# FFN cluster-hit bookkeeping, first-unit softmax placement and the ordering of the kernel's tail

A Trainium2 kernel in Tile, reviewed for correctness before it was run.

## The reference

~~~python
import numpy as np
import jax
import jax.numpy as jnp
def _softmax(x, axis=-1):
    return jax.nn.softmax(x, axis=axis)
def _gelu(x):
    return jax.nn.gelu(x, approximate=True)
def _silu(x):
    return jax.nn.silu(x)
def _sigmoid(x):
    return jax.nn.sigmoid(x)
def _layernorm(x, axis=-1, eps=1e-05):
    m = jnp.mean(x, axis=axis, keepdims=True)
    v = jnp.var(x, axis=axis, keepdims=True)
    return (x - m) / jnp.sqrt(v + eps)
def _scatter_add(tgt, idx, src, axis=0):
    return tgt.at[idx].add(src)
def _segment_sum(src, seg, n):
    return jax.ops.segment_sum(src, seg, n)
kernel_name = 'mk_seq_preln_d1_jaxref_r8_61decb'
def setup_inputs(seed: int=0):
    np.random.seed(seed)
    _w = jnp.asarray
    def _L0_attn_setup():
        import jax, jax.numpy as jnp
        import numpy as np
        import math
        NH, NKV, D = (32, 8, 128)
        def _alibi_slopes(n):
            cp2 = 2 ** math.floor(math.log2(n))
            base = 2.0 ** (-8.0 / cp2)
            slopes = base ** np.arange(1, cp2 + 1, dtype=np.float32)
            if cp2 != n:
                extra_base = 2.0 ** (-4.0 / cp2)
                extra = extra_base ** np.arange(1, 1 + 2 * (n - cp2), 2, dtype=np.float32)
                slopes = np.concatenate([slopes, extra])
            return slopes.astype(np.float32)
        key = jax.random.key(seed)
        k1, k2, k3 = jax.random.split(key, 3)
        B, S, H = (4, 128, 512)
        qkv_out = NH * D + 2 * NKV * D
        return {'hidden_states': jax.random.normal(k1, (B, S, H), jnp.float32) * 0.02, 'w_qkv': jax.random.normal(k2, (H, qkv_out), jnp.float32) * 0.02, 'w_o': jax.random.normal(k3, (NH * D, H), jnp.float32) * 0.02}
    _L0_attn_in = _L0_attn_setup()
    def _L0_ffn_setup():
        import jax, jax.numpy as jnp
        import numpy as np
        IN_F = 512
        OUT_F = 512
        N_CLUSTERS = 64
        THRESHOLD = 0.01
        TEMPERATURE = 0.1
        BATCH, SEQ = (4, 256)
        key = jax.random.key(seed)
        k1, k2, k3, k4, k5 = jax.random.split(key, 5)
        s = 1.0 / np.sqrt(IN_F)
        return {'input': jax.random.normal(k1, (BATCH, SEQ, IN_F), dtype=jnp.float32), 'weight': jax.random.normal(k2, (OUT_F, IN_F), dtype=jnp.float32) * s, 'bias': jax.random.uniform(k3, (OUT_F,), dtype=jnp.float32, minval=-s, maxval=s), 'centroids': jax.random.normal(k4, (N_CLUSTERS, IN_F), dtype=jnp.float32) * s, 'assignments': jax.random.randint(k5, (OUT_F,), 0, N_CLUSTERS, dtype=jnp.int32)}
    _L0_ffn_in = _L0_ffn_setup()
    _d = {'L0_attn_hidden_states': _L0_attn_in['hidden_states'], 'L0_attn_w_qkv': _L0_attn_in['w_qkv'], 'L0_attn_w_o': _L0_attn_in['w_o'], 'L0_ffn_weight': _L0_ffn_in['weight'], 'L0_ffn_bias': _L0_ffn_in['bias'], 'L0_ffn_centroids': _L0_ffn_in['centroids'], 'L0_ffn_assignments': _L0_ffn_in['assignments']}
    _x0 = _d['L0_attn_hidden_states']
    _d['L0_attn_hidden_states'] = jax.random.normal(jax.random.fold_in(jax.random.key(seed), 1), (8, 256, 512), dtype=_x0.dtype)
    del _x0
    return _d
def reference(L0_attn_hidden_states, L0_attn_w_qkv, L0_attn_w_o, L0_ffn_weight, L0_ffn_bias, L0_ffn_centroids, L0_ffn_assignments):
    def _L0_attn_ref(hidden_states, w_qkv, w_o):
        import jax, jax.numpy as jnp
        import numpy as np
        import math
        NH, NKV, D = (32, 8, 128)
        def _alibi_slopes(n):
            cp2 = 2 ** math.floor(math.log2(n))
            base = 2.0 ** (-8.0 / cp2)
            slopes = base ** np.arange(1, cp2 + 1, dtype=np.float32)
            if cp2 != n:
                extra_base = 2.0 ** (-4.0 / cp2)
                extra = extra_base ** np.arange(1, 1 + 2 * (n - cp2), 2, dtype=np.float32)
                slopes = np.concatenate([slopes, extra])
            return slopes.astype(np.float32)
        B, S, H = hidden_states.shape
        G = NH // NKV
        scale = D ** (-0.5)
        qkv = hidden_states @ w_qkv
        q = qkv[..., :NH * D].reshape(B, S, NKV, G, D)
        k = qkv[..., NH * D:NH * D + NKV * D].reshape(B, S, NKV, D)
        v = qkv[..., NH * D + NKV * D:].reshape(B, S, NKV, D)
        scores = jnp.einsum('bqhgd,bkhd->bhgqk', q, k) * scale
        slopes = jnp.asarray(_alibi_slopes(NH)).reshape(NKV, G)
        pos = jnp.arange(S)
        rel = pos[:, None] - pos[None, :]
        sqrt_dist = jnp.sqrt(jnp.maximum(rel, 0).astype(jnp.float32))
        bias = -slopes[:, :, None, None] * sqrt_dist
        bias = jnp.where(rel[None, None] >= 0, bias, -jnp.inf)
        attn = jax.nn.softmax(scores + bias[None], axis=-1)
        out = jnp.einsum('bhgqk,bkhd->bqhgd', attn, v).reshape(B, S, NH * D)
        return out @ w_o
    def _L0_ffn_ref(input, weight, bias, centroids, assignments):
        import jax, jax.numpy as jnp
        import numpy as np
        IN_F = 512
        OUT_F = 512
        N_CLUSTERS = 64
        THRESHOLD = 0.01
        TEMPERATURE = 0.1
        BATCH, SEQ = (4, 256)
        shape = input.shape
        x = input.reshape(-1, shape[-1])
        dots = jax.nn.softmax(x @ centroids.T / TEMPERATURE, axis=-1)
        hits = dots > THRESHOLD
        query_sel = jnp.any(hits, axis=1)
        cluster_sel = jnp.any(hits, axis=0)
        row_sel = cluster_sel[assignments]
        dense = x @ weight.T + bias
        out = jnp.where(query_sel[:, None] & row_sel[None, :], dense, jnp.zeros((), dense.dtype))
        return out.reshape(*shape[:-1], -1)
    x = L0_attn_hidden_states
    x = x + _L0_attn_ref(_layernorm(x, axis=-1), L0_attn_w_qkv, L0_attn_w_o)
    x = x + _L0_ffn_ref(_layernorm(x, axis=-1), L0_ffn_weight, L0_ffn_bias, L0_ffn_centroids, L0_ffn_assignments)
    return x
_drawn_inputs = setup_inputs
def setup_inputs(seed=0):
    import zlib
    import numpy as np
    out = dict(_drawn_inputs(seed))
    spreads = {}
    factors = {'L0_ffn_bias': 3.354}
    for name, (base, spread) in spreads.items():
        noise = np.random.default_rng([zlib.crc32(name.encode()), seed]).standard_normal(out[name].shape)
        drawn = base * np.exp(spread * noise) if base else spread * noise
        out[name] = jnp.asarray(drawn.astype(out[name].dtype))
    for name, factor in factors.items():
        out[name] = (out[name] * factor).astype(out[name].dtype)
    return out
~~~

## The kernel before

This version passed the check below.

~~~python
import math
from contextlib import ExitStack
import numpy as np
import concourse.bass as bass
import concourse.bacc as bacc
import concourse.tile as tile
from concourse import mybir
from concourse.bass import ts
from concourse.bass_utils import run_bass_kernel_spmd
from concourse.masks import make_identity
from concourse._compat import with_exitstack
F32 = mybir.dt.float32
I32 = mybir.dt.int32
AF = mybir.ActivationFunctionType
ALU = mybir.AluOpType
AX = mybir.AxisListType
PSUM = bass.MemoryType.PSUM
B, S, H = 8, 256, 512
NH, NKV, D = 32, 8, 128
G = NH // NKV
NCL = 64
P = 128
NC_H = H // P
PT_TOK = 2 * S
NPAIR = B // 2
TPP = PT_TOK // P
NT = B * S // P
EPS = 1e-5
THRESHOLD = 0.01
TEMPERATURE = 0.1
MASKED = 3.0e38
X2_BUFS = 8
def alibi_slopes(n):
    base = 2.0 ** (-8.0 / n)
    return [float(s) for s in base ** np.arange(1, n + 1, dtype=np.float32)]
def sqrt_distances():
    k = np.arange(P)[:, None]
    q = np.arange(S)[None, :]
    d = np.where(q >= k, np.sqrt(np.maximum(q - k, 0).astype(np.float32)), np.float32(MASKED))
    return np.ascontiguousarray(d.astype(np.float32))
@with_exitstack
def block_kernel(
    ctx: ExitStack,
    tc: tile.TileContext,
    x: bass.AP,
    w_qkv: bass.AP,
    w_o: bass.AP,
    w_ffn_t: bass.AP,
    ffn_bias: bass.AP,
    centroids_t: bass.AP,
    assignments: bass.AP,
    dist: bass.AP,
    out: bass.AP,
):
    nc = tc.nc
    xf = x.flatten_outer_dims()
    of = out.flatten_outer_dims()
    slopes = alibi_slopes(NH)
    ctx.enter_context(tc.manual_schedule())
    const = ctx.enter_context(tc.tile_pool(name="const", bufs=1))
    wpool = ctx.enter_context(tc.tile_pool(name="w", bufs=1))
    work = ctx.enter_context(tc.tile_pool(name="work", bufs=1))
    small = ctx.enter_context(tc.tile_pool(name="small", bufs=4))
    dram = ctx.enter_context(tc.tile_pool(name="dram", bufs=4, space=bass.MemoryType.DRAM))
    p_acc = ctx.enter_context(tc.tile_pool(name="p_acc", bufs=3, space=PSUM))
    p_long = ctx.enter_context(tc.tile_pool(name="p_long", bufs=1, space=PSUM))
    p_sc = ctx.enter_context(tc.tile_pool(name="p_sc", bufs=2, space=PSUM))
    p_tp = ctx.enter_context(tc.tile_pool(name="p_tp", bufs=1, space=PSUM))
    x2_hbm = [dram.tile([PT_TOK, H], F32, tag=f"x2_hbm{p}", name=f"x2_hbm{p}", bufs=1) for p in range(NPAIR - 2)]
    y_hbm = [dram.tile([PT_TOK, H], F32, tag=f"y_hbm{p}", name=f"y_hbm{p}", bufs=1) for p in range(NPAIR - 2)]
    alibi_hbm = [dram.tile([P, G * S], F32, tag=f"al_hbm{kv}", name=f"al_hbm{kv}", bufs=1) for kv in range(NKV)]
    sub = ALU.subtract
    gp, ve = nc.gpsimd.tensor_tensor, nc.vector.tensor_tensor
    def a_side(raw, s1, s2, s4):
        return dict(A11=raw[0], A12=raw[1], A21=raw[2], A22=raw[3], S1=s1, S2=s2, S3=raw[2], S4=s4)
    def b_side(raw, t1, t2, t4):
        return dict(B11=raw[0], B12=raw[1], B21=raw[2], B22=raw[3], T1=t1, T2=t2, T3=raw[1], T4=t4)
    def a_sums(tt, a, which="S1 S2 S3 S4"):
        for s in which.split():
            if callable(a[s]):
                a[s] = a[s]()
            if s == "S1":
                tt(a["S1"], a["A21"], a["A22"], ALU.add)
            elif s == "S2":
                tt(a["S2"], a["S1"], a["A11"], sub)
            elif s == "S3":
                tt(a["S3"], a["A11"], a["A21"], sub)
            else:
                tt(a["S4"], a["A12"], a["S2"], sub)
    def b_sums(tt, b, which="T1 T2 T3 T4"):
        for s in which.split():
            if callable(b[s]):
                b[s] = b[s]()
            if s == "T1":
                tt(b["T1"], b["B12"], b["B11"], sub)
            elif s == "T2":
                tt(b["T2"], b["B22"], b["T1"], sub)
            elif s == "T3":
                tt(b["T3"], b["B22"], b["B12"], sub)
            else:
                tt(b["T4"], b["B21"], b["T2"], sub)
    FACTORS = {1: ("A11", "B11"), 2: ("A12", "B21"), 3: ("S4", "B22"), 4: ("A22", "T4"),
               5: ("S1", "T1"), 6: ("S2", "T2"), 7: ("S3", "T3")}
    def strassen(name, tag, a, b, pairs, c, n):
        ps = {}
        def product(i, bank, first):
            mms = pairs(a[FACTORS[i][0]], b[FACTORS[i][1]])
            for j, (cols, lhsT, rhs) in enumerate(mms):
                nc.tensor.matmul(bank[:, cols], lhsT=lhsT, rhs=rhs, start=first and j == 0,
                                 stop=j == len(mms) - 1, skip_group_check=True)
        def like(bank, x):
            return bank[:, :n] if len(x.shape) == 2 else bank[:, :n].rearrange("p (e t) -> p e t", e=x.shape[1])
        def step(i):
            if i in (1, "5p") or i == 5 and 5 not in ps:
                at = 1 if i == 1 else 5
                pool, t = (p_long, tag) if i == 1 else (p_acc, "acc")
                ps[at] = pool.tile([P, 512], F32, tag=t, name=f"ps_{name}{'ac'[at == 5]}")
                if at == 5:
                    product(5, ps[5], True)
            if i in (1, 6, 7, 4):
                product(i, ps[1], i == 1)
                x = c[{1: 0, 6: 1, 7: 3, 4: 2}[i]]
                nc.scalar.copy(x, like(ps[1], x))
            elif i == 2:
                bank = p_acc.tile([P, 512], F32, tag="acc", name=f"ps_{name}b")
                product(2, bank, True)
                nc.vector.tensor_add(c[0], c[0], like(bank, c[0]))
            elif i == 5:
                nc.vector.tensor_add(c[3], c[3], like(ps[5], c[3]))
            elif i == 3:
                product(3, ps[5], False)
                nc.vector.tensor_add(c[1], c[1], like(ps[5], c[1]))
        return step
    x2 = {}
    def load_x2(t):
        x2[t] = work.tile([P, H], F32, tag="x2", name=f"x2_{t}", bufs=X2_BUFS)
        nc.sync.dma_start(x2[t], xf[ts(t, P), :])
    xn_sb = {}
    wv, wk, wq, wo = {}, {}, {}, {}
    HH = H // 2
    def load_wv(p, half, behind=None):
        w = wpool.tile([P, NC_H, 512], F32, tag="wv", name="wv")
        if behind is not None:
            nc.gpsimd.tensor_copy(w[:, 0, :1], behind[:, 0, :1])
        nc.sync.dma_start(
            w, w_qkv[:, (NH + NKV) * D + half * 512 : (NH + NKV) * D + (half + 1) * 512]
            .rearrange("(c p) n -> p c n", p=P))
        wv[p, half] = [w[:, 2 * k : 2 * k + 2, ts(m, HH)] for m in range(2) for k in range(2)]
    def load_w_ffn():
        w = wpool.tile([P, NC_H, H + NCL], F32, tag="wv", name="w_ffn")
        nc.sync.dma_start(w[:, :, :H], w_ffn_t.rearrange("(c p) n -> p c n", p=P))
        nc.sync.dma_start(w[:, :, H:], centroids_t.rearrange("(c p) n -> p c n", p=P))
        return w
    def load_wk(p, j):
        w = wpool.tile([P, NC_H, 2 * D], F32, tag="wk", name="wk")
        nc.sync.dma_start(
            w, w_qkv[:, (NH + 2 * j) * D : (NH + 2 * j + 2) * D].rearrange("(c p) n -> p c n", p=P))
        wk[p, j] = [w[:, 2 * k : 2 * k + 2, ts(m, D)] for m in range(2) for k in range(2)]
    def sum_weights(tt, blocks, at, n, which="S1 S2 S3 S4"):
        s = wpool.tile([P, 3, 2, n], F32, tag="e_t", name="e_t")
        blocks[at] = a_side(blocks[at], *(s[:, j] for j in range(3)))
        a_sums(tt, blocks[at], which)
    def load_wq(g):
        kv = g % NKV
        w = wpool.tile([P, NC_H, G * D], F32, tag="wq", name="wq", bufs=2)
        nc.sync.dma_start(
            w, w_qkv[:, kv * G * D : (kv + 1) * G * D].rearrange("(c p) n -> p c n", p=P))
        v = w.rearrange("p (k c) (e m d) -> p k c e m d", k=2, e=2, m=2)
        s = [lambda n=n, b=b: wpool.tile([P, 2, 2, D], F32, tag=f"wq_{n}", name=f"wq_{n}", bufs=b)
             for n, b in (("s1", 2), ("s2", 1), ("s4", 1))]
        wq[g] = a_side([v[:, k, :, :, m, :] for m in range(2) for k in range(2)], *s)
    def load_wo(g):
        kv = g % NKV
        w = wpool.tile([P, 2, 2, 2, HH], F32, tag="wo", name="wo", bufs=2)
        nc.sync.dma_start(
            w.rearrange("p e k n c -> p (e k) (n c)"),
            w_o[kv * G * D : (kv + 1) * G * D, :].rearrange("(h p) n -> p h n", p=P))
        t = [lambda n=n, b=b: wpool.tile([P, 2, HH], F32, tag=f"wo_{n}", name=f"wo_{n}", bufs=b)
             for n, b in (("t1", 2), ("t2", 1), ("t4", 1))]
        wo[g] = b_side([w[:, :, k, n, :] for k in range(2) for n in range(2)], *t)
    for i in range(TPP):
        load_x2(i)
    load_wk(0, 0)
    load_wq(0)
    eps = const.tile([P, 1], F32, name="eps")
    nc.gpsimd.memset(eps, EPS)
    ones = const.tile([P, P], F32, name="ones")
    nc.gpsimd.memset(ones, 1.0)
    ident = const.tile([P, P], F32, name="ident")
    make_identity(nc, ident)
    dist_sb = const.tile([P, S], F32, name="dist_sb")
    nc.gpsimd.dma_start(dist_sb, dist)
    hits_any = const.tile([P, NCL], F32, name="hits_any")
    nc.vector.memset(hits_any, 0.0)
    bias_bc = const.tile([P, H], F32, name="bias_bc")
    def norm_stats(*tiles):
        n = len(tiles)
        mv = small.tile([P, 2, 2], F32, tag="mv", name="mv", bufs=2)[:, :n]
        for j, t in enumerate(tiles):
            stats = small.tile([P, 6], F32, tag="stats", name=f"stats_{t}")
            nc.vector.bn_stats(stats, x2[t])
            nc.vector.bn_aggr(mv[:, j], stats)
        return mv, tiles
    def norm_root(found):
        mv, tiles = found
        rstd = small.tile([P, 2], F32, tag="rstd", name="rstd", bufs=2)[:, : len(tiles)]
        nc.scalar.activation(rstd, mv[:, :, 1], AF.Sqrt, bias=eps)
        return mv, tiles, rstd
    def norm_scale(found):
        mv, tiles, rstd = found
        nc.vector.reciprocal(rstd, rstd)
        shift = small.tile([P, 2], F32, tag="shift", name="shift", bufs=2)[:, : len(tiles)]
        nc.vector.scalar_tensor_tensor(shift, mv[:, :, 0], -1.0, rstd, ALU.mult, ALU.mult)
        return tiles, rstd, shift
    def norm_write(found, tags=("xn", "xn"), by_vector=False):
        tiles, rstd, shift = found
        for j, t in enumerate(tiles):
            xn = xn_sb[t] = work.tile([P, H], F32, tag=tags[j], name=f"xn_{t}", bufs=2)
            if by_vector:
                nc.vector.tensor_scalar(xn, x2[t], rstd[:, j : j + 1], shift[:, j : j + 1], ALU.mult, ALU.add)
                continue
            nc.scalar.activation(xn, x2[t], AF.Identity, bias=shift[:, j : j + 1], scale=rstd[:, j : j + 1])
    def normalise(found, tags=("xn", "xn")):
        norm_write(norm_scale(norm_root(found)), tags)
    def transpose_into(dst, xn, t, tp=None, copy=nc.scalar.copy):
        if tp is None:
            tp = p_tp.tile([P, 512], F32, tag="tp", name=f"tpx_{t}")
        for c in range(NC_H):
            nc.tensor.transpose(tp[:, ts(c, P)], xn[:, ts(c, P)], ident)
        copy(dst, tp.rearrange("p (c q) -> p c q", c=NC_H))
    xT = {}
    xB = {}
    def norm_tile(p, i, **kw):
        if i == 0:
            xT[p] = work.tile([P, NC_H, PT_TOK], F32, tag="xT", name="xT", bufs=2)
        t = p * TPP + i
        transpose_into(xT[p][:, :, ts(i, P)], xn_sb[t], t, **kw)
    def sum_x(p, which):
        if p in xB:
            b_sums(ve, xB[p], which)
            return
        s = work.tile([P, 3, 2, S], F32, tag="xT_t", name="xT_t")
        xB[p] = b_side([xT[p][:, 2 * k : 2 * k + 2, ts(n, S)] for k in range(2) for n in range(2)],
                       *(s[:, j] for j in range(3)))
        b_sums(ve, xB[p], which)
    kT_sb, qT_sb, v_sb = {}, {}, {}
    def project_v(p, half, i):
        if i == 0:
            v_sb[p, half] = work.tile([P, TPP, 512], F32, tag="v", name="v", bufs=2)
        v = v_sb[p, half]
        return strassen("v", "aw", wv[p, half], xB[p],
                        lambda w, x: [(slice(0, HH), x[:, c, ts(i, P)], w[:, c, :]) for c in range(2)],
                        [v[:, n * 2 + i, ts(m, HH)] for m in range(2) for n in range(2)], HH)
    def project_k(p, j):
        kT = kT_sb[p, j] = work.tile([P, 2, PT_TOK], F32, tag="kT", name="kT", bufs=2)
        return strassen("k", "aw", wk[p, j], xB[p],
                        lambda w, x: [(slice(0, S), w[:, c, :], x[:, c, :]) for c in range(2)],
                        [kT[:, m, ts(n, S)] for m in range(2) for n in range(2)], S)
    def project_q(g):
        qT = qT_sb[g] = work.tile([P, G, PT_TOK], F32, tag="qT", name="qT", bufs=2)
        v = qT.rearrange("p (e m) t -> p e m t", m=2)
        return strassen("q", "aq", wq[g], xB[g // NKV],
                        lambda w, x: [(ts(e, S), w[:, c, e, :], x[:, c, :]) for e in range(2) for c in range(2)],
                        [v[:, :, m, ts(n, S)] for m in range(2) for n in range(2)], 512)
    bias_sb = {}
    def alibi_bias(g):
        p, kv = divmod(g, NKV)
        t = bias_sb[g] = work.tile([P, G, S], F32, tag="alibi", name="alibi", bufs=2)
        if p == 0:
            for h in range(G):
                nc.gpsimd.tensor_scalar(t[:, h, :], dist_sb, -slopes[kv * G + h], None, ALU.mult)
            nc.sync.dma_start(alibi_hbm[kv], t.rearrange("p h q -> p (h q)"))
        else:
            nc.sync.dma_start(t.rearrange("p h q -> p (h q)"), alibi_hbm[kv])
    K0, K1 = G * S, G * P
    J0, J1 = K0 // 32, K1 // 32
    s_sb, inv_sb, bc_sb = {}, {}, {}
    def scores(u, i):
        g, bb = divmod(u, 2)
        qT, kT = qT_sb[g], kT_sb[g // NKV, g % NKV // 2][:, g % 2, :]
        t0 = bb * S
        bias = bias_sb[g]
        if i == 0:
            s_sb[u] = work.tile([P, K0 + K1], F32, tag="s", name="s", bufs=3)
        s = s_sb[u]
        sc = p_sc.tile([P, 512], F32, tag="sc", name="sc")
        if i < 2:
            hh = 2 * i
            nc.tensor.matmul(sc, lhsT=kT[:, t0 : t0 + P], rhs=qT[:, hh : hh + 2, t0 : t0 + S],
                             start=True, stop=True)
            nc.vector.scalar_tensor_tensor(
                s[:, hh * S : (hh + 2) * S], sc, D ** -0.5,
                bias[:, hh : hh + 2, :].rearrange("p h q -> p (h q)"), ALU.mult, ALU.add)
        else:
            nc.tensor.matmul(sc, lhsT=kT[:, t0 + P : t0 + S], rhs=qT[:, :, t0 + P : t0 + S],
                             start=True, stop=True)
            nc.vector.scalar_tensor_tensor(
                s[:, K0:].rearrange("p (h q) -> p h q", h=G), sc.rearrange("p (h q) -> p h q", h=G),
                D ** -0.5, bias[:, :, :P], ALU.mult, ALU.add)
    def over_keys(s, r, which, op):
        a, b = which * J0, 2 * J0 + which * J1
        first, second = r[:, a : a + J0], r[:, b : b + J1]
        nc.vector.tensor_reduce(first, s[:, :K0].rearrange("p (j q) -> p j q", q=32), AX.X, op, apply_transpose=True)
        nc.vector.tensor_reduce(second, s[:, K0:].rearrange("p (j q) -> p j q", q=32), AX.X, op, apply_transpose=True)
        late = first.rearrange("p (h i) -> p h i", h=G)[:, :, 4:8]
        nc.vector.tensor_tensor(late, late, second.rearrange("p (h i) -> p h i", h=G), op)
    def over_quadrants(u, r, has_max, has_sum):
        lo, hi = (0 if has_max else J0), (2 * J0 if has_sum else J0)
        tp = p_tp.tile([P, 512], F32, tag="tp", name="tp_r")
        nc.tensor.transpose(tp[:hi, :P], r[:, :hi], ident)
        row = small.tile([2 * J0, 32], F32, tag="row", name="row", bufs=2)
        for on, a, op in ((has_max, 0, ALU.max), (has_sum, J0, ALU.add)):
            if on:
                nc.vector.tensor_reduce(row[a : a + J0], tp[a : a + J0, :P].rearrange("j (c q) -> j q c", q=32),
                                        AX.X, op)
        if has_sum:
            nc.vector.reciprocal(row[J0:], row[J0:])
        hbm = dram.tile([2 * J0, 32], F32, tag="row_hbm", name="row_hbm")
        nc.sync.dma_start(hbm[lo:hi], row[lo:hi])
        for on, i in ((has_max, 0), (has_sum, 1)):
            if on:
                if i == 0 or u == 0:
                    bc_sb[u] = work.tile([P, 2, G, S], F32, tag="bc", name="bc")
                to = bc_sb[min(u, NU - 1)][:, i if u < NU else 0]
                if i == 1:
                    inv_sb[u - 1] = to
                nc.sync.dma_start(to.rearrange("p h q -> p (h q)"),
                                  hbm[ts(i, J0)].rearrange("j q -> (j q)").partition_broadcast(P))
    def subtract_max(u, i):
        s, mx = s_sb[u], bc_sb[u][:, 0]
        if i == 0:
            k0 = s[:, :K0].rearrange("p (h q) -> p h q", h=G)
            gp(k0, k0, mx, sub)
        else:
            k1 = s[:, K0:].rearrange("p (h q) -> p h q", h=G)
            ve(k1, k1, mx[:, :, P:], sub)
    o_sb = {}
    def attend(u, e):
        g, bb = divmod(u, 2)
        p, kv = divmod(g, NKV)
        v = v_sb[p, kv // 4]
        vc = ts(kv % 4, D)
        i0 = bb * 2
        pT, inv = s_sb[u], inv_sb[u]
        if e == 0:
            oT = work.tile([P, 2, 2, 2, P], F32, tag="oT", name="oT")
            o_s = work.tile([P, 3, 2, P], F32, tag="o_s", name="o_s")
            o_sb[u] = oT, a_side([oT[:, :, k, m, :] for m in range(2) for k in range(2)],
                                 *(o_s[:, j] for j in range(3)))
        oT = o_sb[u][0]
        hh = 2 * e
        av = p_acc.tile([P, 512], F32, tag="acc", name="av")
        av3 = av.rearrange("p (h q) -> p h q", h=2)
        nc.tensor.matmul(av, lhsT=v[:, i0, vc], rhs=pT[:, hh * S : (hh + 2) * S], start=True, stop=False)
        nc.tensor.matmul(av3[:, :, P:S], lhsT=v[:, i0 + 1, vc],
                         rhs=pT[:, K0 + hh * P : K0 + (hh + 2) * P].rearrange("p (h q) -> p h q", h=2),
                         start=False, stop=True)
        ve(oT[:, e].rearrange("p k m q -> p k (m q)"), av3, inv[:, hh : hh + 2, :], ALU.mult)
    late_adds = []
    def project_out(u):
        direct = u == NU - 1
        g, bb = divmod(u, 2)
        a, b = o_sb[u][1], wo[g]
        t = g // NKV * TPP + bb * 2
        c11, c12, c21, c22 = (x2[t + m][:, ts(n, HH)] for m in range(2) for n in range(2))
        snap = None if direct else work.tile([P, 3, HH], F32, tag="snap", name="snap")
        ps = {}
        def product(i, bank, first):
            x, y = a[FACTORS[i][0]], b[FACTORS[i][1]]
            for e in range(2):
                nc.tensor.matmul(bank[:, :HH], lhsT=x[:, e, :], rhs=y[:, e, :], start=first and e == 0,
                                 stop=e == 1, skip_group_check=True)
        def step(i):
            if i in (1, 6, 7, 4):
                if i == 1:
                    ps[1] = p_long.tile([P, 512], F32, tag="aw", name="ps_oa")
                product(i, ps[1], i == 1)
                if i == 4:
                    nc.vector.tensor_add(c21, c21, ps[1][:, :HH])
                else:
                    j, c = {1: (0, c11), 6: (1, c12), 7: (2, c22)}[i]
                    if direct:
                        nc.vector.tensor_add(c, c, ps[1][:, :HH])
                        return
                    nc.scalar.copy(snap[:, j], ps[1][:, :HH])
                    late_adds.append((c, snap[:, j]))
            elif i == 2:
                bank = p_acc.tile([P, 512], F32, tag="acc", name="ps_ob")
                product(2, bank, True)
                nc.vector.tensor_add(c11, c11, bank[:, :HH])
            else:
                if i == 5:
                    ps[5] = p_acc.tile([P, 512], F32, tag="acc", name="ps_oc")
                product(i, ps[5], i == 5)
                c = c22 if i == 5 else c12
                nc.vector.tensor_add(c, c, ps[5][:, :HH])
        return step
    def flush_adds():
        for c, s in late_adds:
            gp(c, c, s, ALU.add)
        late_adds.clear()
    y_sb, xnT_sb, stores = {}, {}, []
    def ffn_transpose(t, tag="xnT", **kw):
        xnT_sb[t] = work.tile([P, NC_H, P], F32, tag=tag, name=f"xnT_{tag}")
        transpose_into(xnT_sb[t], xn_sb[t], t, **kw)
    ffn_sb = {}
    SPLIT = (1, 2, 3)
    def ffn_product(t, w, at, n, bank, chunks=range(NC_H)):
        for c in chunks:
            nc.tensor.matmul(bank[:, :n], lhsT=xnT_sb[t][:, c, :], rhs=w[:, c, at : at + n],
                             start=c == 0, stop=c == NC_H - 1)
    def ffn_logits_product(t, w_ffn, pool=p_sc, tag="sc"):
        lg = pool.tile([P, 512], F32, tag=tag, name="lg")
        ffn_product(t, w_ffn, H, NCL, lg)
        ffn_sb[t] = lg[:, :NCL]
    def ffn_dense(t, w_ffn, chunks=range(NC_H), pool=p_acc, tag="acc"):
        if 0 in chunks:
            y_sb[t] = [pool.tile([P, 512], F32, tag=tag, name="ps_f")]
        ffn_product(t, w_ffn, 0, H, y_sb[t][0], chunks)
    def ffn_second(t, w_ffn):
        second = p_sc.tile([P, 512], F32, tag="sc", name="ps_lg")
        ffn_product(t, w_ffn, HH, HH + NCL, second)
        ffn_sb[t] = second[:, HH : HH + NCL]
        y_sb[t] = [None, second[:, :HH]]
    def ffn_first(t, w_ffn):
        first = p_acc.tile([P, 512], F32, tag="acc", name="ps_f")
        ffn_product(t, w_ffn, 0, HH, first)
        y_sb[t][0] = first[:, :HH]
    def ffn_max(t):
        lg = ffn_sb[t]
        nmax = small.tile([P, 1], F32, tag="cmax", name="cmax")
        nc.vector.tensor_reduce(nmax, lg, AX.X, ALU.max, negate=True)
        nc.vector.tensor_scalar(nmax, nmax, 1.0 / TEMPERATURE, None, ALU.mult)
        ffn_sb[t] = lg, nmax
    def ffn_exp(t, e=None):
        lg, nmax = ffn_sb[t]
        if e is None:
            e = small.tile([P, NCL], F32, tag="e", name="e", bufs=3)
        esum = small.tile([P, 1], F32, tag="esum", name="esum")
        nc.scalar.activation(e, lg, AF.Exp, bias=nmax, scale=1.0 / TEMPERATURE, accum_out=esum)
        ffn_sb[t] = e, esum
    def ffn_bias_add(t, y=None):
        if y is None:
            y = work.tile([P, H], F32, tag="y", name="y", bufs=2)
        n = H // len(y_sb[t])
        for h, ps in enumerate(y_sb[t]):
            nc.vector.tensor_add(y[:, ts(h, n)], ps, bias_bc[:, ts(h, n)])
        y_sb[t] = y
    def ffn_hits(t):
        e, esum = ffn_sb[t]
        nc.vector.reciprocal(esum, esum)
        nc.vector.tensor_scalar(e, e, esum, THRESHOLD, ALU.mult, ALU.is_gt)
        nc.vector.tensor_tensor(hits_any, hits_any, e, ALU.max)
    def ffn_qsel(t):
        qsel = small.tile([P, 1], F32, tag="qsel", name="qsel")
        nc.vector.tensor_reduce(qsel, ffn_sb[t][0], AX.X, ALU.max)
        ffn_sb[t] = qsel
    def ffn_end(t):
        p, i = divmod(t, TPP)
        y, qsel = y_sb[t], ffn_sb[t]
        if t in SPLIT:
            nc.vector.tensor_scalar(y, y, qsel, None, ALU.mult)
        else:
            nc.vector.scalar_tensor_tensor(y, y, qsel, x2[t], ALU.mult, ALU.add)
        if p < NPAIR - 2:
            stores.append((y_hbm[p][ts(i, P), :], y))
            stores.append((x2_hbm[p][ts(i, P), :], x2[t]))
    NG = NPAIR * NKV
    NU = 2 * NG
    SPP = 2 * NKV
    onehot = const.tile([NCL, H], F32, name="onehot")
    def load_assignments():
        asg = work.tile([NCL, H], I32, tag="y", name="asg", bufs=2)
        nc.sync.dma_start(asg, assignments.partition_broadcast(NCL))
        return asg
    def onehot_of_columns(asg):
        wrap = work.tile([NCL, H], F32, tag="y", name="wrap", bufs=2)
        nc.vector.tensor_copy(onehot, asg)
        nc.vector.tensor_scalar(wrap, onehot, 0.0, float(NCL), ALU.is_lt, ALU.mult)
        nc.vector.tensor_add(onehot, onehot, wrap)
        nc.vector.tensor_scalar(onehot, onehot, 0.0, float(NCL - 1), ALU.max, ALU.min)
        cid_i = const.tile([NCL, 1], I32, name="cid_i")
        nc.gpsimd.iota(cid_i, pattern=[[0, 1]], base=0, channel_multiplier=1)
        cid = const.tile([NCL, 1], F32, name="cid")
        nc.vector.tensor_copy(cid, cid_i)
        nc.vector.tensor_scalar(onehot, onehot, cid, None, ALU.is_equal)
    warm = small.tile([P, 1], F32, tag="qsel", name="warm")
    nc.scalar.activation(warm, eps, AF.Sqrt)
    tp1 = p_sc.tile([P, 512], F32, tag="sc", name="tpx_1")
    tp2 = p_sc.tile([P, 512], F32, tag="sc", name="tpx_2")
    for i in range(14):
        nc.tensor.matmul(tp1[:, :P], lhsT=ones, rhs=ones, start=True, stop=True)
    found0 = norm_root(norm_stats(0))
    found1 = norm_root(norm_stats(1))
    norm_write(norm_scale(found0))
    norm_write(norm_scale(found1), by_vector=True)
    found23 = norm_stats(2, 3)
    norm_tile(0, 0)
    sum_x(0, "")
    norm_tile(0, 1, tp=tp1)
    norm_write(norm_scale(norm_root(found23)), tags=("y", "y"))
    alibi_bias(0)
    sum_weights(gp, wk, (0, 0), D, "S1")
    load_wv(0, 0, wk[0, 0]["S1"])
    a_sums(gp, wk[0, 0], "S2 S3 S4")
    a_sums(gp, wq[0], "S1 S2")
    load_wq(1)
    load_wo(0)
    nc.sync.dma_start(bias_bc, ffn_bias.partition_broadcast(P))
    k, q = project_k(0, 0), project_q(0)
    k(1), k(2)
    norm_tile(0, 2, tp=tp2, copy=nc.vector.tensor_copy)
    norm_tile(0, 3)
    sum_x(0, "T1 T2")
    a_sums(gp, wq[0], "S3 S4")
    q(1), q(2)
    sum_x(0, "T3 T4")
    k("5p"), q(6), k(6), q(7), k(7), k(5), q(4), k(4)
    q_first = q
    a_sums(gp, wq[1], "S1 S2 S3")
    w_ffn = None
    y_late = None
    back = []
    last = NT - TPP
    first_late = last - TPP
    found = None
    for u in range(NU + 2):
        g, bb = divmod(u, 2)
        p, kv = divmod(g, NKV)
        slot = u % SPP
        own, old, out_ = u < NU, 0 < u <= NU, u >= 2
        more_q, more_p = own and g + 1 < NG, own and p + 1 < NPAIR
        r = small.tile([P, 2 * (J0 + J1)], F32, tag="r", name="r", bufs=2) if own or old else None
        nothing = lambda i: None
        if own:
            scores(u, 0)
            scores(u, 1)
        flush_adds()
        if bb == 0 and g >= 1:
            b_sums(gp, wo[g - 1], "T2 T4")
        if 1 < u < NU:
            subtract_max(u - 1, 0)
        e, qq = nothing, nothing
        if own and u > 0 and slot in (0, 1, 8, 9):
            e = project_v(p, slot // 8, bb)
        elif own and slot in (3, 7, 11):
            e = project_k(p, (slot + 1) // 4)
        elif more_p and slot == 15:
            e = project_k(p + 1, 0)
        if more_q:
            if bb == 0:
                q = project_q(g + 1)
            qq = q
        ww = {}
        def w(*steps):
            for i in steps:
                if out_:
                    if i == 1:
                        ww[0] = project_out(u - 2)
                    ww[0](i)
        t_ffn = None
        if own and 3 <= slot < 7 and 0 < p < NPAIR - 1:
            t_ffn = (p - 1) * TPP + slot - 3
        if u >= NU - 2:
            t_ffn = first_late + u - (NU - 2)
        def f(part):
            if t_ffn is not None:
                if part == 0:
                    ffn_transpose(t_ffn)
                elif part == 1:
                    ffn_second(t_ffn, w_ffn)
                elif part == 1.5:
                    ffn_first(t_ffn, w_ffn)
                    ffn_max(t_ffn)
                    ffn_exp(t_ffn)
                elif part == 2:
                    ffn_bias_add(t_ffn, y_late[:, t_ffn % TPP, :] if t_ffn >= first_late else None)
                else:
                    ffn_hits(t_ffn)
                    ffn_qsel(t_ffn)
                    ffn_end(t_ffn)
        t_norm = None
        if more_p and slot in (10, 11):
            t_norm = (p + 1) * TPP + 2 * (slot - 10)
        elif own and p > 0 and slot in (2, 4) and p < NPAIR - 1:
            t_norm = (p - 1) * TPP + slot - 2
        elif u in (NU - 3, NU - 1):
            t_norm = (NPAIR - 2) * TPP + u - (NU - 3)
            if u == NU - 3:
                found_late = norm_stats(t_norm + 2, t_norm + 3)
        def norm(part):
            nonlocal found
            if t_norm is not None:
                found = (lambda _: norm_stats(t_norm, t_norm + 1), norm_root, norm_scale, norm_write)[part](found)
        def max_and_old():
            scores(u, 2)
            over_keys(s_sb[u], r, 0, ALU.max)
            if u > 1:
                subtract_max(u - 1, 1)
            if u > 0 and slot in (0, 8):
                a_sums(ve, wv[p, slot // 8], "S3 S4")
        def more_sums():
            if more_p and slot == 14:
                sum_x(p + 1, "T3 T4")
        def exp_old():
            if u > 1:
                nc.scalar.activation(s_sb[u - 1], s_sb[u - 1], AF.Exp)
        def sum_old():
            if old:
                over_keys(s_sb[u - 1], r, 1, ALU.add)
        alone = u == 0 or NU - 2 <= u < NU
        def rows_max():
            if alone:
                over_quadrants(u, r, True, False)
        def rows():
            if old:
                over_quadrants(u, r, own and not alone, True)
        def behind_rows():
            f(3)
            norm(2)
            if own and (slot == 7 or slot == 15 and more_p):
                sum_weights(ve, wv, (p, 1) if slot == 7 else (p + 1, 0), HH, "S1 S2")
            if more_p and slot == 13:
                sum_x(p + 1, "T1 T2")
        def av(i):
            if out_:
                attend(u - 2, i)
                if i == 1:
                    a_sums(gp, o_sb[u - 2][1])
        def x(i):
            if more_p and slot in (11, 12):
                norm_tile(p + 1, 2 * (slot - 11) + i)
        if u == 0:
            k(3), max_and_old()
            sum_weights(ve, wv, (0, 0), HH, "")
            e = project_v(0, 0, 0)
            q_first("5p"), e(1), e(2), q_first(5), q_first(3), rows_max()
            a_sums(ve, wv[0, 0])
            qq(1), e(6), qq(2), e(7), e(5), qq(6), e(4), e(3), qq(7)
            subtract_max(0, 0), subtract_max(0, 1)
            nc.scalar.activation(s_sb[0], s_sb[0], AF.Exp)
        elif bb == 0 and own:
            qq(1), e(1), max_and_old(), e(2), f(0), av(0), e(6), exp_old(), av(1), more_sums(), f(1), rows_max(), f(1.5), e(7), qq(2)
            if u == 4:
                onehot_of_columns(asg)
            f(2), norm(0), e(5), e(4), qq(6), e(3), x(0), w(1), x(1), sum_old(), w(5, 6), norm(1), qq(7), w(2)
            rows(), behind_rows(), w(7, 3), norm(3), w(4)
        elif u < NU - 1:
            e(1), qq(4), e(2), max_and_old(), f(0), e(6), av(0), exp_old(), e(7), av(1), f(1), f(1.5), e(5), qq(5)
            f(2), norm(0), e(4), e(3), x(0), w(1), x(1), sum_old(), w(5, 6), norm(1), qq(3), w(2)
            rows(), behind_rows()
            if u == NU - 3:
                found_late = norm_scale(norm_root(found_late))
            w(7, 3), norm(3), w(4)
        elif own:
            max_and_old(), f(0), av(0), exp_old(), av(1), rows_max(), f(1), f(1.5)
            f(2), w(1), sum_old(), w(5, 6), w(2)
            rows(), subtract_max(u, 0), subtract_max(u, 1)
            w(7)
            norm_write(found_late)
            nc.scalar.activation(s_sb[u], s_sb[u], AF.Exp)
            w(3), w(4)
            t_old = t_ffn
        elif bb == 0:
            sum_old(), av(0), f(0), av(1), f(1), rows()
            ffn_first(t_ffn, w_ffn), w(1, 5)
            ffn_max(t_ffn), ffn_exp(t_ffn)
            f(2), w(6)
            flush_adds()
            ffn_hits(t_old), ffn_qsel(t_old), ffn_end(t_old)
            w(2, 7)
            flush_adds()
            w(3, 4)
            found = norm_stats(last, last + 1)
            t_old = t_ffn
        else:
            av(0), f(0)
            found = norm_scale(norm_root(found))
            av(1), norm_write(found, tags=("y", "y")), f(1)
            ffn_hits(t_old), ffn_qsel(t_old), ffn_end(t_old)
            ffn_max(t_ffn), ffn_exp(t_ffn)
            w(1, 2, 5, 6, 3)
            found = norm_root(norm_stats(last + 2))
            w(7)
            ffn_transpose(last, "bc")
            ffn_transpose(last + 1, "snap", tp=p_long.tile([P, 512], F32, tag="aq", name="tpx_late"))
            norm_write(norm_scale(found))
            w(4)
            normalise(norm_stats(last + 3))
            ffn_first(t_ffn, w_ffn)
        for dst, src in stores:
            nc.sync.dma_start(dst, src)
        stores.clear()
        if bb == 0:
            if own and g + 2 < NG:
                load_wq(g + 2)
            if more_q:
                alibi_bias(g + 1)
                a_sums(gp, wq[g + 1], "S4")
            if slot in (2, 6, 10) and own or more_p and slot == 14:
                sum_weights(gp, wk, (p + (slot == 14), (slot + 2) // 4 % 4), D)
        else:
            if own and g + 2 < NG:
                a_sums(gp, wq[g + 2], "S1 S2 S3")
            if own:
                b_sums(gp, wo[g], "T1 T3")
            if more_q:
                load_wo(g + 1)
        if own and slot in (0, 4, 8):
            load_wk(p, slot // 4 + 1)
        if more_p and slot == 12:
            load_wk(p + 1, 0)
        if own and slot == 1 and 0 < p < NPAIR - 1 or u == NU - 6:
            w_ffn = load_w_ffn()
        if own and slot == (6 if 0 < p < NPAIR - 1 else 4):
            load_wv(p, 1)
        if more_p and slot == 10:
            load_wv(p + 1, 0)
        if more_p and slot == 8:
            for i in range(TPP):
                load_x2((p + 1) * TPP + i)
        if u == 2:
            asg = load_assignments()
        if u == NU - 3:
            y_late = work.tile([P, TPP, H], F32, tag="v", name="y_late", bufs=2)
        if u == NU:
            for i, (tag, pool) in enumerate((("xT", work), ("wq", wpool))):
                both = []
                for hbm in (x2_hbm[i], y_hbm[i]):
                    t = pool.tile([P, TPP, H], F32, tag=tag, name=f"back_{tag}", bufs=2)
                    nc.sync.dma_start(t, hbm.rearrange("(i p) h -> p i h", p=P))
                    both.append(t)
                back.append(both)
            y_last = [work.tile([P, 2, H], F32, tag=tag, name=f"y_{tag}", bufs=2) for tag in ("kT", "alibi")]
    y_of = lambda i: y_last[i // 2][:, i % 2, :]
    copy = nc.vector.tensor_copy
    ffn_logits_product(last, w_ffn)
    ffn_transpose(last + 2, copy=copy)
    ffn_bias_add(last - 1, y_late[:, TPP - 1, :])
    ffn_logits_product(last + 1, w_ffn, p_long, "aq")
    ffn_transpose(last + 3, "o_s", tp=p_acc.tile([P, 512], F32, tag="acc", name="tpx_late"), copy=copy)
    ffn_max(last), ffn_exp(last)
    ffn_max(last + 1), ffn_exp(last + 1)
    ffn_logits_product(last + 2, w_ffn, p_long, "aw"), ffn_logits_product(last + 3, w_ffn)
    ffn_hits(last - 1), ffn_qsel(last - 1)
    ffn_max(last + 2), ffn_exp(last + 2)
    ffn_hits(last), ffn_hits(last + 1)
    ffn_max(last + 3), ffn_exp(last + 3, work.tile([P, NCL], F32, tag="kT", name="e_last", bufs=2))
    ffn_dense(last, w_ffn, (0, 1))
    ffn_hits(last + 2), ffn_hits(last + 3)
    cnt = p_tp.tile([P, 512], F32, tag="tp", name="cnt")
    nc.tensor.matmul(cnt[:NCL, :P], lhsT=hits_any, rhs=ones, start=True, stop=True)
    for i in (0, 1):
        ffn_qsel(last + i)
    csel = work.tile([NCL, P], F32, tag="oT", name="csel")
    nc.vector.tensor_scalar(csel, cnt[:NCL, :P], 0.0, None, ALU.is_gt)
    rsel = p_tp.tile([P, 512], F32, tag="tp", name="rsel")
    nc.tensor.matmul(rsel, lhsT=csel, rhs=onehot, start=True, stop=True)
    ffn_end(last - 1)
    for i in (2, 3):
        ffn_qsel(last + i)
    for i in range(TPP):
        nc.vector.scalar_tensor_tensor(y_of(i), bias_bc, ffn_sb[last + i], x2[last + i], ALU.mult, ALU.add)
    ffn_dense(last, w_ffn, (2, 3)), ffn_dense(last + 1, w_ffn), ffn_dense(last + 2, w_ffn)
    for h, (pool, tag) in enumerate(((p_acc, "acc"), (p_sc, "sc"))):
        half = pool.tile([P, 512], F32, tag=tag, name="ps_f")
        ffn_product(last + 3, w_ffn, h * HH, HH, half)
        y_sb[last + 3] = y_sb.get(last + 3, []) + [half[:, :HH]]
    rsel_sb = work.tile([P, H], F32, tag="s", name="rsel_sb", bufs=3)
    def choose(t, mask, xt, yt, queue, cols=slice(0, H)):
        if t >= last:
            for ps in y_sb[t] if len(y_sb[t]) == 1 else [y_sb[t][cols.start // HH]]:
                nc.vector.scalar_tensor_tensor(yt[:, cols], ps, ffn_sb[t], yt[:, cols], ALU.mult, ALU.add)
        nc.vector.copy_predicated(xt[:, cols], mask[:, cols].bitcast(I32), yt[:, cols])
        queue.dma_start(of[ts(t, P), cols], xt[:, cols])
    def choose_split(t, queue):
        xt, yt = back[0][0][:, t, :], back[0][1][:, t, :]
        gp(yt, yt, rsel_sb, ALU.mult)
        gp(xt, xt, yt, ALU.add)
        queue.dma_start(of[ts(t, P), :], xt)
    sp, act = nc.sync, nc.scalar
    choose(8, rsel, x2[8], y_sb[8], sp)
    choose(9, rsel, x2[9], y_sb[9], sp)
    nc.scalar.copy(rsel_sb, rsel)
    choose(10, rsel_sb, x2[10], y_sb[10], act)
    choose(11, rsel_sb, x2[11], y_sb[11], sp)
    choose_split(SPLIT[0], act)
    xt, yt = back[1]
    nc.vector.copy_predicated(xt, rsel_sb.bitcast(I32).unsqueeze(1).to_broadcast([P, TPP, H]), yt)
    sp.dma_start(of[PT_TOK : 2 * PT_TOK, :].rearrange("(i p) h -> p i h", p=P), xt)
    choose(0, rsel_sb, back[0][0][:, 0, :], back[0][1][:, 0, :], act)
    choose_split(SPLIT[1], act)
    choose(last, rsel_sb, x2[last], y_of(0), sp)
    choose(last + 1, rsel_sb, x2[last + 1], y_of(1), sp)
    choose_split(SPLIT[2], act)
    choose(last + 2, rsel_sb, x2[last + 2], y_of(2), sp)
    choose(last + 3, rsel_sb, x2[last + 3], y_of(3), act, slice(0, HH))
    choose(last + 3, rsel_sb, x2[last + 3], y_of(3), sp, slice(HH, H))
def kernel(**inputs):
    arrays = {
        "x": np.ascontiguousarray(inputs["L0_attn_hidden_states"]),
        "w_qkv": np.ascontiguousarray(inputs["L0_attn_w_qkv"]),
        "w_o": np.ascontiguousarray(inputs["L0_attn_w_o"]),
        "w_ffn_t": np.ascontiguousarray(np.asarray(inputs["L0_ffn_weight"]).T),
        "ffn_bias": np.ascontiguousarray(inputs["L0_ffn_bias"]),
        "centroids_t": np.ascontiguousarray(np.asarray(inputs["L0_ffn_centroids"]).T),
        "assignments": np.ascontiguousarray(inputs["L0_ffn_assignments"]),
        "dist": sqrt_distances(),
    }
    nc = bacc.Bacc("TRN2", target_bir_lowering=False, num_devices=1)
    args = [
        nc.dram_tensor(f"in_{name}", a.shape, mybir.dt.from_np(a.dtype), kind="ExternalInput").ap()
        for name, a in arrays.items()
    ]
    args.append(nc.dram_tensor("out_0", (B, S, H), F32, kind="ExternalOutput").ap())
    with tile.TileContext(nc) as tc:
        block_kernel(tc, *args)
    r = run_bass_kernel_spmd(nc, [{f"in_{name}": a for name, a in arrays.items()}], core_ids=[0])
    return r.results[0]["out_0"]
~~~

## The change

The change keeps a running maximum of the cluster probabilities in `prob_max` and thresholds it once at the end, so each token tile needs one fused Vector instruction instead of two. The query flag is now derived in `ffn_qsel` from the unnormalised maximum and the reciprocal sum. In the tail, all hit updates run first, so the row-selection matmuls start earlier and the query flags follow off the critical path. The first unit's max subtraction and exp move to the start of unit 1, which gets its own interleaving, and the final stores are reordered and mostly read the mask straight from PSUM.

~~~diff
--- before.py
+++ after.py
@@ -189,10 +189,10 @@
     ident = const.tile([P, P], F32, name="ident")
     make_identity(nc, ident)
     dist_sb = const.tile([P, S], F32, name="dist_sb")
     nc.gpsimd.dma_start(dist_sb, dist)
-    hits_any = const.tile([P, NCL], F32, name="hits_any")
-    nc.vector.memset(hits_any, 0.0)
+    prob_max = const.tile([P, NCL], F32, name="prob_max")
+    nc.vector.memset(prob_max, 0.0)
     bias_bc = const.tile([P, H], F32, name="bias_bc")
     def norm_stats(*tiles):
         n = len(tiles)
         mv = small.tile([P, 2, 2], F32, tag="mv", name="mv", bufs=2)[:, :n]
@@ -448,13 +448,14 @@
         y_sb[t] = y
     def ffn_hits(t):
         e, esum = ffn_sb[t]
         nc.vector.reciprocal(esum, esum)
-        nc.vector.tensor_scalar(e, e, esum, THRESHOLD, ALU.mult, ALU.is_gt)
-        nc.vector.tensor_tensor(hits_any, hits_any, e, ALU.max)
+        nc.vector.scalar_tensor_tensor(prob_max, e, esum, prob_max, ALU.mult, ALU.max)
     def ffn_qsel(t):
+        e, rec = ffn_sb[t]
         qsel = small.tile([P, 1], F32, tag="qsel", name="qsel")
-        nc.vector.tensor_reduce(qsel, ffn_sb[t][0], AX.X, ALU.max)
+        nc.vector.tensor_reduce(qsel, e, AX.X, ALU.max)
+        nc.vector.tensor_scalar(qsel, qsel, rec, THRESHOLD, ALU.mult, ALU.is_gt)
         ffn_sb[t] = qsel
     def ffn_end(t):
         p, i = divmod(t, TPP)
         y, qsel = y_sb[t], ffn_sb[t]
@@ -531,8 +532,11 @@
         own, old, out_ = u < NU, 0 < u <= NU, u >= 2
         more_q, more_p = own and g + 1 < NG, own and p + 1 < NPAIR
         r = small.tile([P, 2 * (J0 + J1)], F32, tag="r", name="r", bufs=2) if own or old else None
         nothing = lambda i: None
+        if u == 1:
+            subtract_max(0, 0), subtract_max(0, 1)
+            nc.scalar.activation(s_sb[0], s_sb[0], AF.Exp)
         if own:
             scores(u, 0)
             scores(u, 1)
         flush_adds()
@@ -633,13 +637,13 @@
         if u == 0:
             k(3), max_and_old()
             sum_weights(ve, wv, (0, 0), HH, "")
             e = project_v(0, 0, 0)
-            q_first("5p"), e(1), e(2), q_first(5), q_first(3), rows_max()
+            q_first("5p"), e(1), q_first(5), e(2), rows_max(), q_first(3)
             a_sums(ve, wv[0, 0])
             qq(1), e(6), qq(2), e(7), e(5), qq(6), e(4), e(3), qq(7)
-            subtract_max(0, 0), subtract_max(0, 1)
-            nc.scalar.activation(s_sb[0], s_sb[0], AF.Exp)
+        elif u == 1:
+            e(1), qq(4), e(2), max_and_old(), sum_old(), e(6), qq(5), e(7), e(5), e(4), e(3), qq(3), rows()
         elif bb == 0 and own:
             qq(1), e(1), max_and_old(), e(2), f(0), av(0), e(6), exp_old(), av(1), more_sums(), f(1), rows_max(), f(1.5), e(7), qq(2)
             if u == 4:
                 onehot_of_columns(asg)
@@ -673,20 +677,19 @@
             w(3, 4)
             found = norm_stats(last, last + 1)
             t_old = t_ffn
         else:
-            av(0), f(0)
+            av(0), f(0), ffn_hits(t_old), ffn_qsel(t_old)
             found = norm_scale(norm_root(found))
-            av(1), norm_write(found, tags=("y", "y")), f(1)
-            ffn_hits(t_old), ffn_qsel(t_old), ffn_end(t_old)
+            av(1), norm_write(found, tags=("y", "y")), f(1), ffn_end(t_old)
             ffn_max(t_ffn), ffn_exp(t_ffn)
             w(1, 2, 5, 6, 3)
             found = norm_root(norm_stats(last + 2))
             w(7)
             ffn_transpose(last, "bc")
             ffn_transpose(last + 1, "snap", tp=p_long.tile([P, 512], F32, tag="aq", name="tpx_late"))
             norm_write(norm_scale(found))
-            w(4)
+            ffn_hits(t_ffn), w(4)
             normalise(norm_stats(last + 3))
             ffn_first(t_ffn, w_ffn)
         for dst, src in stores:
             nc.sync.dma_start(dst, src)
@@ -741,35 +744,35 @@
     ffn_transpose(last + 3, "o_s", tp=p_acc.tile([P, 512], F32, tag="acc", name="tpx_late"), copy=copy)
     ffn_max(last), ffn_exp(last)
     ffn_max(last + 1), ffn_exp(last + 1)
     ffn_logits_product(last + 2, w_ffn, p_long, "aw"), ffn_logits_product(last + 3, w_ffn)
-    ffn_hits(last - 1), ffn_qsel(last - 1)
     ffn_max(last + 2), ffn_exp(last + 2)
-    ffn_hits(last), ffn_hits(last + 1)
     ffn_max(last + 3), ffn_exp(last + 3, work.tile([P, NCL], F32, tag="kT", name="e_last", bufs=2))
-    ffn_dense(last, w_ffn, (0, 1))
-    ffn_hits(last + 2), ffn_hits(last + 3)
+    ffn_dense(last, w_ffn, (0, 1, 2))
+    for i in range(TPP):
+        ffn_hits(last + i)
+    hits = work.tile([P, NCL], F32, tag="kT", name="hits", bufs=2)
+    nc.vector.tensor_scalar(hits, prob_max, THRESHOLD, None, ALU.is_gt)
     cnt = p_tp.tile([P, 512], F32, tag="tp", name="cnt")
-    nc.tensor.matmul(cnt[:NCL, :P], lhsT=hits_any, rhs=ones, start=True, stop=True)
-    for i in (0, 1):
-        ffn_qsel(last + i)
+    nc.tensor.matmul(cnt[:NCL, :P], lhsT=hits, rhs=ones, start=True, stop=True)
+    ffn_qsel(last)
     csel = work.tile([NCL, P], F32, tag="oT", name="csel")
     nc.vector.tensor_scalar(csel, cnt[:NCL, :P], 0.0, None, ALU.is_gt)
     rsel = p_tp.tile([P, 512], F32, tag="tp", name="rsel")
     nc.tensor.matmul(rsel, lhsT=csel, rhs=onehot, start=True, stop=True)
-    ffn_end(last - 1)
-    for i in (2, 3):
+    ffn_qsel(last - 1), ffn_end(last - 1)
+    for i in (1, 2, 3):
         ffn_qsel(last + i)
     for i in range(TPP):
         nc.vector.scalar_tensor_tensor(y_of(i), bias_bc, ffn_sb[last + i], x2[last + i], ALU.mult, ALU.add)
-    ffn_dense(last, w_ffn, (2, 3)), ffn_dense(last + 1, w_ffn), ffn_dense(last + 2, w_ffn)
+    ffn_dense(last, w_ffn, (3,)), ffn_dense(last + 1, w_ffn), ffn_dense(last + 2, w_ffn)
     for h, (pool, tag) in enumerate(((p_acc, "acc"), (p_sc, "sc"))):
         half = pool.tile([P, 512], F32, tag=tag, name="ps_f")
         ffn_product(last + 3, w_ffn, h * HH, HH, half)
         y_sb[last + 3] = y_sb.get(last + 3, []) + [half[:, :HH]]
     rsel_sb = work.tile([P, H], F32, tag="s", name="rsel_sb", bufs=3)
-    def choose(t, mask, xt, yt, queue, cols=slice(0, H)):
-        if t >= last:
+    def choose(t, mask, xt, yt, queue, cols=slice(0, H), done=False):
+        if t >= last and not done:
             for ps in y_sb[t] if len(y_sb[t]) == 1 else [y_sb[t][cols.start // HH]]:
                 nc.vector.scalar_tensor_tensor(yt[:, cols], ps, ffn_sb[t], yt[:, cols], ALU.mult, ALU.add)
         nc.vector.copy_predicated(xt[:, cols], mask[:, cols].bitcast(I32), yt[:, cols])
         queue.dma_start(of[ts(t, P), cols], xt[:, cols])
@@ -779,24 +782,25 @@
         gp(xt, xt, yt, ALU.add)
         queue.dma_start(of[ts(t, P), :], xt)
     sp, act = nc.sync, nc.scalar
     choose(8, rsel, x2[8], y_sb[8], sp)
-    choose(9, rsel, x2[9], y_sb[9], sp)
     nc.scalar.copy(rsel_sb, rsel)
-    choose(10, rsel_sb, x2[10], y_sb[10], act)
-    choose(11, rsel_sb, x2[11], y_sb[11], sp)
+    nc.vector.scalar_tensor_tensor(y_of(0), y_sb[last][0], ffn_sb[last], y_of(0), ALU.mult, ALU.add)
+    choose(9, rsel, x2[9], y_sb[9], act)
+    choose(10, rsel, x2[10], y_sb[10], sp)
     choose_split(SPLIT[0], act)
+    choose(11, rsel, x2[11], y_sb[11], sp)
+    choose(last, rsel, x2[last], y_of(0), sp, done=True)
+    choose(0, rsel, back[0][0][:, 0, :], back[0][1][:, 0, :], sp)
+    choose_split(SPLIT[1], act)
+    choose(last + 1, rsel, x2[last + 1], y_of(1), sp)
     xt, yt = back[1]
-    nc.vector.copy_predicated(xt, rsel_sb.bitcast(I32).unsqueeze(1).to_broadcast([P, TPP, H]), yt)
+    nc.vector.copy_predicated(xt, rsel.bitcast(I32).unsqueeze(1).to_broadcast([P, TPP, H]), yt)
     sp.dma_start(of[PT_TOK : 2 * PT_TOK, :].rearrange("(i p) h -> p i h", p=P), xt)
-    choose(0, rsel_sb, back[0][0][:, 0, :], back[0][1][:, 0, :], act)
-    choose_split(SPLIT[1], act)
-    choose(last, rsel_sb, x2[last], y_of(0), sp)
-    choose(last + 1, rsel_sb, x2[last + 1], y_of(1), sp)
     choose_split(SPLIT[2], act)
-    choose(last + 2, rsel_sb, x2[last + 2], y_of(2), sp)
-    choose(last + 3, rsel_sb, x2[last + 3], y_of(3), act, slice(0, HH))
-    choose(last + 3, rsel_sb, x2[last + 3], y_of(3), sp, slice(HH, H))
+    choose(last + 2, rsel, x2[last + 2], y_of(2), sp)
+    choose(last + 3, rsel, x2[last + 3], y_of(3), act, slice(0, HH))
+    choose(last + 3, rsel, x2[last + 3], y_of(3), sp, slice(HH, H))
 def kernel(**inputs):
     arrays = {
         "x": np.ascontiguousarray(inputs["L0_attn_hidden_states"]),
         "w_qkv": np.ascontiguousarray(inputs["L0_attn_w_qkv"]),
~~~

## The check

The check is the build for the chip, then a run in the instruction-level simulator with its race detector on. The run must end, and the outputs must be finite and agree with the reference within bounds. The ways it can end:

A. it passes
B. a data race: two accesses to the same memory (SBUF, PSUM or DRAM) that nothing orders, a PSUM bank conflict among them
C. a semaphore race: a wait that different increments can meet, or an increment or clear that is not ordered with a wait and can change what the wait sees
D. deadlock or hang: instructions wait on each other for ever, whether the build finds the cycle, the simulator stops, or the run times out
E. NaN or inf turns up in an output or on the way
F. wrong values: finite, but they differ from the reference by more than the check allows
G. a read of memory that was never written or still holds another tile's data, or an access out of bounds
H. the build refuses the kernel: no space, an operand or instruction that the hardware rules do not allow, or a check of the builder such as low-precision accumulation
I. the chip stops the program with an error

## The review, before the run

**Slots of `e` and `esum` in the tail (least trust).** `ffn_exp` is untouched: `e` has `bufs=3`, and `esum` takes the `small` pool's default of 4. Their lifetimes did change. `ffn_qsel` now reads both `e` and `rec`, so each pair lives until its qsel.

With NU=64, `last`=12. Unit 65 runs exp(11) and `ffn_hits(t_ffn)` for tile 11. ffn_qsel(11) now comes only after the `rsel` matmul.

Instructions in code order after the loop:
- ACT: exp(12), exp(13), exp(14), exp(15). The last writes its `e` into a `kT` slot.
- Vector: max(12..15), hits(12), hits(13), hits(14), hits(15), threshold into `hits`, qsel(12), csel, qsel(11), qsel(13..15).

At exp(14) the three `e` slots hold tiles 11, 12 and 13, and each still has a qsel to come. The earliest release is qsel(12), which follows hits(14) on Vector. hits(14) reads the `e` and `esum` that exp(14) writes. The cycle is exp(14) → slot freed by qsel(12) → hits(14) ahead of it on Vector → exp(14).

The old code ran `ffn_hits(last - 1), ffn_qsel(last - 1)` before exp(14), which freed tile 11's slot. That line is gone and `bufs` stayed at 3.

`esum` has a second cycle of the same kind. At exp(15), tiles 11 to 14 fill all four slots, and hits(15) precedes every qsel that could free one. Moving `e_last` to `kT` does not help `esum`.

The escape would be Vector running qsel(12) before hits(14), since its operands are ready. The kernel enters `tc.manual_schedule()` and interleaves by hand, so each engine most likely keeps code order. An allocation cycle is then found at build.

**Other slots.** `qsel` has 4: order 12, 11, 13, 14, 15, and `ffn_end(last - 1)` frees 11 before 13. Safe. `kT` has 2: `e_last`, `hits`, then `y_kT` at its first write, after qsel(15) and the `cnt` matmul. Safe. `cmax` is freed by each exp. Safe.

**PSUM.** Three `acc` banks hold dense 12, 13 and 14. The first half of tile 15 waits for the `y_of(0)` update, which Vector reaches after choose(8) without needing that half. Safe. In unit 1, `qq(5)` and `e(5)` hold two `acc` banks after `e(2)` is drained. Safe. `rsel` is read by both ACT and Vector, as before; these two engines' same-bank accesses to the one tile are serialised by Tile. Each `copy_predicated` has only its mask in PSUM, so the one-PSUM-input limit in the Trainium skill's PSUM page holds.

**Units 0 and 1.** `rows_max()` still follows `over_keys`. subtract_max(0, ·) and Exp precede `sum_old()`, and the two subtract_max(0, ·) calls release `bc_sb[0]` before `rows()` writes `bc_sb[1]` into the single `bc` slot. `project_q(1)` steps remain 1, 2, 6, 7, then 4, 5, 3. The helpers dropped from unit 1 (`f`, `av`, `w`, `x`, `norm`, `exp_old`, `behind_rows`) were no-ops there. Safe.

**Unit 65.** hits(10) and qsel(10) precede `ffn_end(10)`, and hits(11) follows exp(11). Safe.

**Numerics.** `prob_max` starts at 0, and thresholding a maximum equals the OR of thresholds. max(e)·rec uses the same multiply, and rounding is monotonic. The `rsel` mask is exactly 0 or 1. `done=True` prevents a second add of dense 12. Safe.

**Races and uninitialised reads.** All tiles are tracked. `prob_max` is updated in place on Vector only, and `hits` is fully written before the matmul.

Chances: A 0.15, B 0.02, C 0.01, D 0.75, E 0.01, F 0.02, G 0.01, H 0.03, I 0.00.

Forecast: D.

## The result

The version deadlocked.

~~~text
DeadlockException: Deadlock detected!
Tile e_8599 (needed by I-8601, InstActivation from kernel.py::440) is waiting for a slot of tag 'e' (without tag= or offset=, a tile's tag is its name) of pool 'small' (bufs=3); all of that tag's slots are held by e_8478, e_8577, e_8583.
If the tiles on a line above must be live at the same time, raise bufs= for their tag or give some of them another tag.
  line 820, in kernel: with tile.TileContext(nc) as tc:
~~~

## The repair

A later version passed the same check. Against the failing version:

~~~diff
--- before.py
+++ after.py
@@ -688,7 +688,7 @@
             ffn_transpose(last, "bc")
             ffn_transpose(last + 1, "snap", tp=p_long.tile([P, 512], F32, tag="aq", name="tpx_late"))
             norm_write(norm_scale(found))
-            ffn_hits(t_ffn), w(4)
+            ffn_hits(t_ffn), w(4), ffn_qsel(t_ffn)
             normalise(norm_stats(last + 3))
             ffn_first(t_ffn, w_ffn)
         for dst, src in stores:
@@ -750,7 +750,7 @@
     ffn_dense(last, w_ffn, (0, 1, 2))
     for i in range(TPP):
         ffn_hits(last + i)
-    hits = work.tile([P, NCL], F32, tag="kT", name="hits", bufs=2)
+    hits = work.tile([P, NCL], F32, tag="s", name="hits", bufs=3)
     nc.vector.tensor_scalar(hits, prob_max, THRESHOLD, None, ALU.is_gt)
     cnt = p_tp.tile([P, 512], F32, tag="tp", name="cnt")
     nc.tensor.matmul(cnt[:NCL, :P], lhsT=hits, rhs=ones, start=True, stop=True)
@@ -759,7 +759,7 @@
     nc.vector.tensor_scalar(csel, cnt[:NCL, :P], 0.0, None, ALU.is_gt)
     rsel = p_tp.tile([P, 512], F32, tag="tp", name="rsel")
     nc.tensor.matmul(rsel, lhsT=csel, rhs=onehot, start=True, stop=True)
-    ffn_qsel(last - 1), ffn_end(last - 1)
+    ffn_end(last - 1)
     for i in (1, 2, 3):
         ffn_qsel(last + i)
     for i in range(TPP):
~~~

## Which parts matter

Each of these was run through the same check:

- only the part of the repair at lines 691 to 691 (from `ffn_hits(t_ffn), w(4)`) of the failing version: was refused by the build ("ValueError: too many values to unpack (expected 2) /   line 821, in kernel: block_kernel(tc, *args) /   line 762, in block_kernel: ffn_qsel(last - 1), ffn_end(last - 1)")
- only the part of the repair at lines 753 to 753 (from `hits = work.tile([P, NCL], F32, tag="kT", name="hits", bufs=2)`) of the failing version: deadlocked, as before
- only the part of the repair at lines 762 to 762 (from `ffn_qsel(last - 1), ffn_end(last - 1)`) of the failing version: was refused by the build ("AssertionError: assertion failed: is_int_or_float(scalar) || scalar_sbuf_psum /   line 821, in kernel: block_kernel(tc, *args) /   line 762, in block_kernel: ffn_end(last - 1)")
- the repair without its part at lines 691 to 691 (from `ffn_hits(t_ffn), w(4)`) of the failing version: was refused by the build ("AssertionError: assertion failed: is_int_or_float(scalar) || scalar_sbuf_psum /   line 821, in kernel: block_kernel(tc, *args) /   line 762, in block_kernel: ffn_end(last - 1)")
- the repair without its part at lines 753 to 753 (from `hits = work.tile([P, NCL], F32, tag="kT", name="hits", bufs=2)`) of the failing version: passed the check
- the repair without its part at lines 762 to 762 (from `ffn_qsel(last - 1), ffn_end(last - 1)`) of the failing version: was refused by the build ("ValueError: too many values to unpack (expected 2) /   line 821, in kernel: block_kernel(tc, *args) /   line 762, in block_kernel: ffn_qsel(last - 1), ffn_end(last - 1)")

## Why

**The lines.** `e = small.tile([P, NCL], F32, tag="e", name="e", bufs=3)` gives three slots. An `e` tile is released by its last reader, which is `ffn_qsel`, both before and after the change. What changed is where tile 11's `ffn_qsel` stands. The old tail ran `ffn_hits(last - 1), ffn_qsel(last - 1)` before `ffn_max(last + 2), ffn_exp(last + 2)`. The failing version moves the hits into the loop's last trip and the query flag to `ffn_qsel(last - 1), ffn_end(last - 1)`, after the `rsel` matmul.

**Code order, with `last` = 12.**
1. Loop trip u=65: exp(11), later `ffn_hits(t_ffn)` for tile 11.
2. After the loop: exp(12), exp(13), exp(14), exp(15). The last takes a `kT` slot instead of an `e` slot.
3. Vector: hits(12), hits(13), hits(14), hits(15), then qsel(12).
4. Vector: qsel(11), then qsel(13) to qsel(15).

The waiter, exp(14), stands before every read that could free a slot. Tiles 11, 12 and 13 hold all three slots. The first release is qsel(12), behind hits(14) on Vector, and hits(14) reads what exp(14) writes. So exp(14) waits for qsel(12), qsel(12) waits behind hits(14), and hits(14) waits for exp(14).

**Matching the message.** Counting tiles and instructions after the loop places the numbers. From `e_8577`, the rest of exp(12) and `ffn_max` of 13 take five numbers, so tile 13 is `e_8583`. Its `esum` and activation, two logits products of one tile and four matmuls each, and `ffn_max` of 14 take fifteen more. That makes `e_8599` tile 14 and I-8601 its Exp. `e_8478` is the remaining unreleased tile, tile 11.

**What the repair does.** Line 691 adds `ffn_qsel(t_ffn)` in trip 65, after hits(11) and before the four exps of the tail. Line 762 drops the later call. Tile 11's `e` is then released by a Vector instruction that needs nothing from exp(14), so exp(14) takes its slot. This cures the cycle. The two lines are one move and cannot be split:
- With 691 alone, `ffn_qsel` runs twice on tile 11 and its second unpacking fails ("too many values to unpack (expected 2)").
- With 762 alone, `ffn_end` gets the pair `e, esum` as its scalar and the build's assertion refuses it.

Line 753, which moves `hits` to tag `s`, has nothing to do with the deadlock. Alone it deadlocks as before, and the repair without it passes.

**A second cycle behind the first.** `ffn_qsel` now also reads `rec`, so `esum` lives until the query flag too. It has four slots. At exp(15), tiles 11 to 14 would hold them all, with every releasing qsel behind hits(15). By the code, giving `e` a fourth slot alone would therefore only move the deadlock to `esum` (not run). The repair frees tile 11's `esum` as well, so tiles 12 to 15 fit exactly.

**Not settled.** No run reached the `esum` cycle, and no run tried larger `bufs` for `e` or `esum`. The runs do not show why line 753 was changed.

## On a chip

No program for the chip came out, because the build stopped at the slot cycle. Had the same waits been emitted, the Scalar and Vector engines would wait on each other for ever; the Trainium skill's "Debugging Trainium Hangs" page lists an unsatisfiable set of dependencies as a cause of hangs. The cycle itself rests on the code; no chip run is shown.

## The review in hindsight

The forecast was right, and the deciding step was counting live tiles at one point in code order: "At exp(14) the three `e` slots hold tiles 11, 12 and 13, and each still has a qsel to come." Following the first release, qsel(12), back through hits(14) to exp(14) closed the cycle that the tool then reported for tag `e`.

One statement is loosely put: "Their lifetimes did change. `ffn_qsel` now reads both `e` and `rec`, so each pair lives until its qsel." The old `ffn_qsel` already read `ffn_sb[t][0]`, so `e` lived that long before. Of the two, only `esum` gained a reader in `ffn_qsel`. For `e`, the harm came from moving the call for tile 11, which the review also named ("That line is gone and `bufs` stayed at 3").

The escape it left open, Vector running qsel(12) ahead of hits(14), did not happen. Its finding that the `kT` slots were safe is borne out by the run that kept `hits` in `kT` and passed.

## What to carry to other kernels

When a consumer is moved later in a hand-ordered kernel, recount the live tiles of every tag it reads at each first write of that tag after the consumer's old place. If all slots are held, check that the first releasing read does not sit, on its engine, behind an instruction that needs the waiting tile. A new operand in a late instruction can extend the life of that operand's tile as well, so count each tag separately. Moving the release ahead of the allocation can cure the cycle with no extra slots, as the repair did here.
